# A change to a kernel

A Trainium2 kernel in raw Bass. Each change is traced through the code before it is run; then its result is given, and at the end why.

## The inputs

The reference program's inputs, by name, type and shape:

~~~text
x: float32 [4, 1024, 256]
ctx_768: float32 [4, 64, 192]
L0_xattn_Wq: float32 [256, 256]
L0_xattn_bq: float32 [256]
L0_xattn_Wk: float32 [192, 256]
L0_xattn_bk: float32 [256]
L0_xattn_Wv: float32 [192, 256]
L0_xattn_bv: float32 [256]
L0_ffn_Wg: float32 [8, 256]
L0_ffn_W1: float32 [8, 256, 1024]
L0_ffn_b1: float32 [8, 1024]
L0_ffn_W2: float32 [8, 1024, 256]
L0_ffn_b2: float32 [8, 256]
~~~

## The kernel

This version passes the check below. Parts that the changes do not touch are left out, as marked.

~~~python
from contextlib import ExitStack
import concourse.bass as bass
from concourse import mybir
P = 128
F32 = mybir.dt.float32
F32R = mybir.dt.float32r
BF16 = mybir.dt.bfloat16
I32 = mybir.dt.int32
ALU = mybir.AluOpType
ACT = mybir.ActivationFunctionType
AX = mybir.AxisListType
EPS = 1e-5
# ... lines 13 to 15 left out
def upto(value):
    return max(value, 0) if isinstance(value, int) else value
def xattn_moe(nc, x, ctx_in, Wq, bq, Wk, bk, Wv, bv, Wg, W1, b1, W2, b2, out):
    B, S, D = x.shape
    T = B * S
    KEYS, CD = ctx_in.shape[1:]
    E, _, H = W1.shape
    C = int(round(TOP_K * T * CAP_RATIO / E))
    TILES = T // P
    PAIRS = TILES // 2
    PB = PAIRS // B
    KD = D // P
    HC = H // P
    CR = CD - P
# ... lines 30 to 33 left out
    SLOTS = ST * P
    UNITS = E * UE
# ... lines 36 to 41 stand in the diff
            return stack.enter_context(nc.sbuf_tensor(name, shape, dt))
        def sem(name):
# ... lines 44 to 50 stand in the diff
        zeros = sb("zeros", [P, ROW])
        b1_sb = sb("b1_sb", [E * HC, P])
        b1T = sb("b1T", [P, E * HC])
# ... lines 54 to 64 left out
        def tmp(name, shape, dt=F32):
            return early.enter_context(nc.sbuf_tensor(name, shape, dt))
# ... lines 67 to 71 left out
        before = tmp("before", [P, P], BF16)
        ones_bf = tmp("ones_bf", [P, P], BF16)
        ones = tmp("ones", [P, P])
        mean_w = tmp("mean_w", [P, P])
        minus_half = tmp("minus_half", [P, 2])
# ... lines 77 to 98 stand in the diff
        var1 = tmp("var1", [P, 2, 2])
        rstd1 = tmp("rstd1", [P, 2, 2])
        score = tmp("score", [P, 2, 2, KEYS])
        nmax = tmp("nmax", [P, 2, 2])
        prob = tmp("prob", [P, 2, 2, KEYS])
# ... lines 104 to 110 stand in the diff
        nmean2 = tmp("nmean2", [P, 2, 2])
# ... lines 112 to 123 stand in the diff
        choice = tmp("choice", [P, TOP_K, TILES])
        hot = tmp("hot", [P, TOP_K, TILES, E], BF16)
        rest = tmp("rest", [P, TILES, E])
# ... lines 127 to 146 left out
        h_hi = [sb(f"h_hi{i}", [P, HC, UT * P], F32R) for i in range(2)]
        h_lo = [sb(f"h_lo{i}", [P, HC, UT * P], F32R) for i in range(2)]
# ... lines 149 to 169 stand in the diff
        route = sem("route")
        counts_made = sem("counts_made")
        hot_made, hot_free = sem("hot_made"), sem("hot_free")
        table_made, slots_ready = sem("table_made"), sem("slots_ready")
        w1_in, w2_in = sem("w1_in"), sem("w2_in")
        b2_in = [sem("b2_in0"), sem("b2_in1")]
        w1_hi_made, w1_lo_made, w2_hi_made, w2_lo_made = sem("w1_hi_made"), sem("w1_lo_made"), sem("w2_hi_made"), sem("w2_lo_made")
        rows_in = [sem(f"rows_in{i}") for i in range(3)]
        unit_token_made, gate_copied = sem("unit_token_made"), sem("gate_copied")
        turned, in_hi_made, in_lo_made = sem("turned"), sem("in_hi_made"), sem("in_lo_made")
        up_made, gelu_made, h_hi_made, h_lo_made = sem("up_made"), sem("gelu_made"), sem("h_hi_made"), sem("h_lo_made")
# ... lines 181 to 187 stand in the diff
            if isinstance(i, int):
                return view[i]
            names = "abc"[:len(view.shape) - 1]
            return view[bass.ds(i, 1)].rearrange(f"o {' '.join(names)} -> (o {names[0]}) {' '.join(names[1:])}")
        def cols(ap, start, size):
# ... lines 193 to 204 stand in the diff
                    step(it, u, False)
            for u in range(BODY):
                step(UNITS // BODY - 1, u, True)
# ... lines 208 to 210 left out
            return (UT - 1) * P + tile_rows(u, UT - 1)
        block = stack.enter_context(nc.Block())
# ... lines 213 to 234 stand in the diff
                sp.dma_start(w2_raw[:], one(w2_view, e)).then_inc(w2_in, 16)
# ... lines 236 to 258 stand in the diff
            def step3(it, u, last):
                e = 2 * it + u // UE
                if last and u >= UE:
                    return
                if u % UE == 0:
                    sp.wait_ge(w1_hi_made, 4 * e + 4)
                    sp.wait_ge(w1_lo_made, 4 * e + 4)
                    load_w1(e + 1)
                    sp.wait_ge(w2_hi_made, 4 * e + 4)
                    sp.wait_ge(w2_lo_made, 4 * e + 4)
                    load_w2(e + 1)
                    sp.wait_ge(y_summed, UT * UE * e + 1)
                    load_b2(e + 1, (u // UE + 1) % 2)
            steps_of_part3(sp, step3)
            sp.wait_ge(y_added, 16 * (UT * UNITS + 1))
        @block.gpsimd
        def _(pool):
            n = 0
            def const(ins):
                nonlocal n
# ... lines 279 to 284 stand in the diff
            const(pool.memset(minus_half[:], -0.5))
            const(pool.iota(iota_slot[:], [[1, P]], base=0, channel_multiplier=0, **small))
# ... lines 287 to 292 left out
            pool.wait_ge(zeroed, 4)
            const(pool.affine_select(out=scan_keep[:], in_=scan_keep[:], compare_op=ALU.is_gt, fill=0.0, base=0, pattern=[[0, TOP_K * E], [1, TILES]], channel_multiplier=0))
# ... lines 295 to 300 stand in the diff
                    pool.wait_ge(score_scaled, upto(pair - 1))
                    pool.sem_inc(pool_waits, 1)
# ... lines 303 to 324 stand in the diff
                for b in range(4):
                    pool.wait_ge(w1_hi_made, 4 * e + b + 1)
                    pool.tensor_tensor(w1l[:, b], raw[:, b], w1h[:, b].bitcast(F32), ALU.subtract).then_inc(w1_lo_made, 1)
            def w2_low(e, par):
                w2h, w2l, raw = (a[:].rearrange("p (b c) d -> p b (c d)", b=4) for a in (w2_hi[par], w2_lo[par], w2_raw))
                for b in range(4):
                    pool.wait_ge(w2_hi_made, 4 * e + b + 1)
                    pool.tensor_tensor(w2l[:, b], raw[:, b], w2h[:, b].bitcast(F32), ALU.subtract).then_inc(w2_lo_made, 1)
# ... lines 333 to 336 left out
            def gather(it, u):
                ring, index = u % 3, u % BODY
                unit = BODY * it + u
                pool.tensor_copy(unit_token[:, index], cols(slot_token, UT * unit, UT)).then_inc(unit_token_made, 1)
                pool.wait_ge(unit_token_made, unit + 1)
                pool.sem_inc(pool_waits, 1)
                for j in range(UT):
                    n_rows = tile_rows(u, j)
                    pool.indirect_dma_start(
# ... lines 346 to 356 stand in the diff
            def step3(it, u, last):
# ... lines 358 to 369 left out
                for j in range(UT):
# ... lines 371 to 373 left out
                    pool.sem_inc(pool_waits, 1)
# ... lines 375 to 379 left out
        @block.scalar
# ... lines 381 to 386 stand in the diff
                    act.wait_ge(pT_made, upto(pair - 2))
                    act.wait_ge(pinv_made, upto(pair - 2))
# ... lines 389 to 414 stand in the diff
                act.copy(w1h[:, b], raw[:, b]).then_inc(w1_hi_made, 1)
            def w2_high(e, par, b):
                w2h, raw = (a[:].rearrange("p (b c) d -> p b (c d)", b=4) for a in (w2_hi[par], w2_raw))
                act.copy(w2h[:, b], raw[:, b]).then_inc(w2_hi_made, 1)
# ... lines 419 to 424 left out
            def input_high(it, u):
                unit, N = BODY * it + u, unit_cols(u)
                for k in range(KD):
                    act.wait_ge(turned, unit + 1)
                    act.wait_ge(up_made, upto(HC * (unit - 1) + 1))
                    act.copy(in_hi[u % 2][:, k, 0:N], ps_turn[k][:, 0:N]).then_inc(in_hi_made, 1)
            def gelu(it, u, c):
                unit, N = BODY * it + u, unit_cols(u)
                e, chunk = 2 * it + u // UE, HC * u + c
                n = HC * unit + c
                act.wait_ge(up_made, n + 2)
# ... lines 436 to 442 stand in the diff
            input_high(0, 1)
# ... lines 444 to 462 left out
        def _(dve):
            for begun in (y_summed, y_ready):
                dve.sem_inc(begun, 1)
            dve.memset(zeros[:], 0.0).then_inc(zeroed, 1)
            dve.memset(ones[:], 1.0).then_inc(zeroed, 1)
# ... lines 468 to 470 left out
            dve.memset(mean_w[:], 1.0 / D).then_inc(zeroed, 1)
            dve.memset(gathered[:], 0.0).then_inc(zeroed, 1)
            done = 0
            def prep(ins):
# ... lines 475 to 519 stand in the diff
                    dve.sem_inc(dve_waits, 1)
# ... lines 521 to 570 stand in the diff
                nonlocal n
                n += 1
                ins.then_inc(route, 1)
# ... lines 574 to 580 stand in the diff
                then(dve.tensor_tensor(same[:], left[:], wide(best[:, k]), ALU.is_equal))
                then(dve.tensor_tensor(same[:], same[:], iota_e8[:], ALU.mult))
                then(dve.tensor_reduce(choice[:, k], same[:], AX.X, ALU.min))
# ... lines 584 to 619 left out
            def input_low(it, u):
                unit, N, ring = BODY * it + u, unit_cols(u), u % 3
# ... lines 622 to 645 left out
            def step3(it, u, last):
# ... lines 647 to 654 left out
                for j in range(UT):
                    m, tile = tile_rows(u, j), UT * unit + j
                    dve.wait_ge(down_made, tile + 2)
                    dve.tensor_tensor(y_sum[0:m, j], ps_y[j][0:m, 0:D], b2_wide[0:m, par], ALU.add).then_inc(y_summed, 1)
                    dve.wait_ge(y_summed, tile + 2)
                    dve.tensor_scalar(y_out[0:m, j], y_sum[0:m, j], gate_of[0:m, u % 3, j:j + 1], None, ALU.mult).then_inc(y_ready, 1)
            steps_of_part3(dve, step3)
        @block.tensor
        def _(pe):
# ... lines 664 to 670 stand in the diff
                ins = pe.transpose(bank[0][0:CR, B * KEYS + n * P:B * KEYS + (n + 1) * P], ctx_sb[:, n, P:CD], ident[:])
            ins.then_inc(prep_pe, 1)
            for i in range(KD):
# ... lines 674 to 710 stand in the diff
                    for k in range(KD):
                        for t in range(2):
# ... lines 713 to 761 stand in the diff
            for k in range(TOP_K):
                half = slice(k * E * TILES, (k + 1) * E * TILES)
# ... lines 764 to 774 left out
            def turn(it, u):
                unit, ring = BODY * it + u, u % 3
# ... lines 777 to 783 left out
            def up(it, u):
# ... lines 785 to 790 left out
                for c in range(HC):
                    chunk, cut = HC * u + c, slice(c * P, (c + 1) * P)
                    to = ps_up[chunk % 3][:, 0:N]
# ... lines 794 to 800 left out
            def down(it, u):
# ... lines 802 to 806 left out
                for j in range(UT):
                    m = tile_rows(u, j)
                    to = ps_y[j][0:m, 0:D]
# ... lines 810 to 829 left out
def kernel(**inputs):
# ... lines 831 to 840 left out
    B, S, D = inputs["x"].shape
# ... lines 842 to 845 left out
~~~

## The check

Each version is built for the chip and then run in the instruction-level simulator with its race detector on. The run must end, and the outputs must be finite and agree with the reference within bounds. A version can fail by a data race, a semaphore race, a deadlock, NaN or inf, wrong values, a read of memory that it has not written, or a refusal by the build. The simulator fills memory that was never written with NaN and refuses most reads of bytes that still belong to an earlier tile.

## Change 1, to the kernel above

~~~diff
--- before.py
+++ after.py
@@ -36,6 +36,7 @@
     BODY = 2 * UE
     ROW = D + E
     NT = E * ST
+    KG = KEYS + E
     assert KD == 2 and PB == 4 and ST % UT == 0 and UE == 3 and KEYS == 64 and P < CD <= 2 * P and TILES % 2 == 0
     with ExitStack() as stack:
         def sb(name, shape, dt=F32):
@@ -44,7 +45,7 @@
             return stack.enter_context(nc.semaphore(name))
         rows_dram = nc.dram_tensor("rows_scratch", (T + P, ROW), F32).ap()
         bank = [stack.enter_context(nc.psum_tensor(f"bank{i}", [P, 512], F32)) for i in range(8)]
-        ps_xT, ps_score, ps_pT, ps_att, ps_x2T, ps_logit = bank[0:6]
+        ps_xT, ps_score, ps_pT, ps_att = bank[0], bank[1], bank[2], bank[3:5]
         ps_prefix, ps_total, ps_table = bank[5], bank[6], bank[7]
         ps_up, ps_turn, ps_y = bank[0:3], bank[3:5], bank[5:8]
         ident = sb("ident", [P, P])
@@ -77,22 +78,27 @@
         scan_keep = tmp("scan_keep", [P, TOP_K * E, TILES])
         wq_sb = tmp("wq_sb", [P, KD, D])
         wk_sb = tmp("wk_sb", [P, 2, D])
-        wv_sb = tmp("wv_sb", [P, 2, D])
+        wv_sb = tmp("wv_sb", [P, 2, ROW])
         ctx_sb = tmp("ctx_sb", [P, 2, CD])
         ctxT = tmp("ctxT", [P, 2, B * KEYS])
         bq_sb = tmp("bq_sb", [P, KD])
         bk_sb = tmp("bk_sb", [P, KD])
         bq_wide = tmp("bq_wide", [P, KD, P])
-        bv_sb = tmp("bv_sb", [KEYS, D])
+        bv_col = tmp("bv_col", [P, KD])
+        bv_wide = tmp("bv_wide", [P, KD, KEYS])
+        bv_sb = tmp("bv_sb", [KEYS, ROW])
         wqT = tmp("wqT", [P, KD, D])
+        wvT = tmp("wvT", [P, KD, CD])
         keyT = tmp("keyT", [P, KD, B * KEYS])
         a_raw = tmp("a_raw", [P, KD, B * KEYS])
-        a_sb = tmp("a_sb", [P, KD, B * KEYS])
+        a_sb = tmp("a_sb", [P, KD, B, KG])
         c_sb = tmp("c_sb", [P, B * KEYS])
-        v_sb = tmp("v_sb", [KEYS, B, D])
+        v_sb = tmp("v_sb", [KEYS, B, ROW])
         wg_sb = tmp("wg_sb", [E, D])
+        wg_mean = tmp("wg_mean", [E, 2])
+        wg_mid = tmp("wg_mid", [E, D])
         wgT = tmp("wgT", [P, KD, E])
-        x_sb = tmp("x_sb", [P, 4, 2, D])
+        x_sb = tmp("x_sb", [P, 4, 2, ROW])
         xT = tmp("xT", [P, 2, KD, 2 * P])
         stat1 = tmp("stat1", [P, 2, 2, 6])
         mv1 = tmp("mv1", [P, 2, 2, 2])
@@ -104,7 +110,7 @@
         psum_row = tmp("psum_row", [P, 2, 2])
         pinv = tmp("pinv", [P, 2, 2])
         pT = tmp("pT", [KEYS, 2, 2 * P])
-        x1 = tmp("x1", [P, 2, 2, D])
+        x1 = tmp("x1", [P, 2, 2, ROW])
         stat2 = tmp("stat2", [P, 2, 2, 6])
         mv2 = tmp("mv2", [P, 2, 2, 2])
         var2 = tmp("var2", [P, 2, 2])
@@ -112,12 +118,11 @@
         rstd2 = tmp("rstd2", [P, 2, 2])
         shift2 = tmp("shift2", [P, 2, 2])
         rows = tmp("rows", [P, 4, 2, ROW])
-        x2T = tmp("x2T", [P, 2, KD, 2 * P])
-        gmax = tmp("gmax", [P, 2, 2])
-        gsub = tmp("gsub", [P, 2, 2, E])
-        gexp = tmp("gexp", [P, 2, 2, E])
-        gsum = tmp("gsum", [P, 2, 2])
-        ginv = tmp("ginv", [P, 2, 2])
+        gmax = tmp("gmax", [P, 2, 4])
+        gsub = tmp("gsub", [P, 2, 4, E])
+        gexp = tmp("gexp", [P, 2, 4, E])
+        gsum = tmp("gsum", [P, 2, 4])
+        ginv = tmp("ginv", [P, 2, 4])
         gates = tmp("gates", [P, TILES, E])
         best = tmp("best", [P, TOP_K, TILES])
         same = tmp("same", [P, TILES, E])
@@ -149,21 +154,20 @@
         y_sum = sb("y_sum", [P, UT, D])
         y_out = sb("y_out", [P, UT, D])
         attn_in, b1_in, wg_in = sem("attn_in"), sem("b1_in"), sem("wg_in")
-        pad_stored = sem("pad_stored")
         consts = sem("consts")
         zeroed = sem("zeroed")
         prep_pe, prep_dve = sem("prep_pe"), sem("prep_dve")
         pool_waits, act_waits, dve_waits, pe_waits = sem("pool_waits"), sem("act_waits"), sem("dve_waits"), sem("pe_waits")
         x_in = [sem(f"x_in{i}") for i in range(4)]
         xT_made, xT_copied, scores_made, scores_read = sem("xT_made"), sem("xT_copied"), sem("scores_made"), sem("scores_read")
+        xg_copied = sem("xg_copied")
         stats1_made, mv1_made, var1_made, rstd1_made = sem("stats1_made"), sem("mv1_made"), sem("var1_made"), sem("rstd1_made")
         score_scaled = sem("score_scaled")
         probs_made, pT_made, pT_copied, att_made = sem("probs_made"), sem("pT_made"), sem("pT_copied"), sem("att_made")
         pinv_made, x1_made, stats2_made, mv2_made = sem("pinv_made"), sem("x1_made"), sem("stats2_made"), sem("mv2_made")
         var2_made, rstd2_made, shift2_made, rows_made = sem("var2_made"), sem("rstd2_made"), sem("shift2_made"), sem("rows_made")
         x1_stored = [sem(f"x1_stored{i}") for i in range(2)]
-        rows_stored = [sem(f"rows_stored{i}") for i in range(4)]
-        x2T_made, x2T_copied, logits_made = sem("x2T_made"), sem("x2T_copied"), sem("logits_made")
+        rows_stored = [sem(f"rows_stored{i}") for i in range(2)]
         gmax_made, gsub_made, gexp_made, gsum_made, ginv_made, gates_made, rows_gated = (
             sem("gmax_made"), sem("gsub_made"), sem("gexp_made"), sem("gsum_made"), sem("ginv_made"),
             sem("gates_made"), sem("rows_gated"))
@@ -181,7 +185,7 @@
         down_made, y_summed, y_ready, y_added = sem("down_made"), sem("y_summed"), sem("y_ready"), sem("y_added")
         x_pairs = x.rearrange("b s d -> (b s) d").rearrange("(n t p) d -> n p t d", t=2, p=P)
         out_pairs = out[0:T, :].rearrange("(n t p) d -> n p t d", t=2, p=P)
-        rows_pairs = rows_dram[0:T, :].rearrange("(n t p) d -> n p t d", t=2, p=P)
+        rows_batches = rows_dram[0:T, :].rearrange("(n t p) d -> n p t d", t=4, p=P)
         w1_view = W1.rearrange("e (k p) h -> e p k h", p=P)
         w2_view = W2.rearrange("e (c p) d -> e p c d", p=P)
         def one(view, i):
@@ -193,12 +197,16 @@
             return ap[:, start:start + size] if isinstance(start, int) else ap[:, bass.ds(start, size)]
         def steps_of_part1(eng, step):
             for s in range(PB):
-                step(0, s, [s - lag >= 0 for lag in range(4)])
+                step(0, s, [s - lag >= 0 for lag in range(5)])
             with eng.Fori(1, PAIRS // PB) as it:
                 for j in range(PB):
-                    step(it, j, [True] * 4)
-            for s in range(PAIRS, PAIRS + 3):
-                step(PAIRS // PB, s - PAIRS, [s - lag < PAIRS for lag in range(4)])
+                    step(it, j, [True] * 5)
+            for s in range(PAIRS, PAIRS + PB):
+                step(PAIRS // PB, s - PAIRS, [s - lag < PAIRS for lag in range(5)])
+        def gates_due(it, j):
+            return j % 2 == 1 and not (isinstance(it, int) and it == 0)
+        def gate_batch(it, j):
+            return 2 * it + (j - 3) // 2
         def steps_of_part3(eng, step):
             with eng.Fori(0, UNITS // BODY - 1) as it:
                 for u in range(BODY):
@@ -213,22 +221,24 @@
         @block.sync
         def _(sp):
             def load_x(pair, ring):
-                sp.dma_start(x_sb[:, ring], one(x_pairs, pair)).then_inc(x_in[ring], 16)
+                sp.dma_start(x_sb[:, ring, :, 0:D], one(x_pairs, pair)).then_inc(x_in[ring], 16)
             sp.dma_start(ctx_sb[:], ctx_in.rearrange("b k c -> (b k) c").rearrange("(n p) c -> p n c", p=P)).then_inc(attn_in, 16)
             for w, t in ((Wk, wk_sb), (Wv, wv_sb)):
-                sp.dma_start(t[:, 0, :], w[0:P, :]).then_inc(attn_in, 16)
-                sp.dma_start(t[0:CR, 1, :], w[P:CD, :]).then_inc(attn_in, 16)
+                sp.dma_start(t[:, 0, 0:D], w[0:P, :]).then_inc(attn_in, 16)
+                sp.dma_start(t[0:CR, 1, 0:D], w[P:CD, :]).then_inc(attn_in, 16)
             sp.dma_start(wq_sb[:], Wq.rearrange("(k p) h -> p k h", p=P)).then_inc(attn_in, 16)
             with nc.allow_non_contiguous_dma(reason="two columns of 128 biases"):
                 sp.dma_start(bq_sb[:], bq.rearrange("(k p) -> p k", p=P)).then_inc(attn_in, 16)
                 sp.dma_start(bk_sb[:], bk.rearrange("(k p) -> p k", p=P)).then_inc(attn_in, 16)
-            sp.dma_start(bv_sb[:], bv.rearrange("(o d) -> o d", o=1).to_broadcast([KEYS, D])).then_inc(attn_in, 16)
+                sp.dma_start(bv_col[:], bv.rearrange("(k p) -> p k", p=P)).then_inc(attn_in, 16)
+            sp.dma_start(bv_sb[:, 0:D], bv.rearrange("(o d) -> o d", o=1).to_broadcast([KEYS, D])).then_inc(attn_in, 16)
+            sp.dma_start(wg_sb[:], Wg).then_inc(wg_in, 16)
             load_x(0, 0)
-            load_x(1, 1)
-            sp.dma_start(wg_sb[:], Wg).then_inc(wg_in, 16)
             sp.dma_start(b1_sb[:], b1.rearrange("e (c p) -> (e c) p", p=P)).then_inc(b1_in, 16)
             sp.wait_ge(zeroed, 1)
-            sp.dma_start(rows_dram[T:T + P, :], zeros[:]).then_inc(pad_stored, 16)
+            quarter = P // 4
+            for i, stored in enumerate(x1_stored + rows_stored):
+                sp.dma_start(rows_dram[T + i * quarter:T + (i + 1) * quarter, :], zeros[0:quarter, :]).then_inc(stored, 16)
             def load_w1(e):
                 sp.dma_start(w1_raw[:], one(w1_view, e)).then_inc(w1_in, 16)
             def load_w2(e):
@@ -236,23 +246,14 @@
             def load_b2(e, ring):
                 sp.dma_start(b2_wide[:, ring], (b2[e:e + 1] if isinstance(e, int) else b2[bass.ds(e, 1)]).to_broadcast([P, D])).then_inc(b2_in[ring], 16)
             def step1(it, j, on):
-                ahead = j + 2
-                if on[0] and not (isinstance(it, int) and 4 * it + ahead >= PAIRS):
-                    sp.wait_ge(x1_made, upto(4 * it + ahead - 3))
-                    load_x(4 * it + ahead, ahead % 4)
-                if on[1]:
-                    sp.wait_ge(x1_made, 4 * it + j)
-                    sp.dma_start(one(out_pairs, 4 * it + j - 1), x1[:, (j - 1) % 2]).then_inc(x1_stored[(j - 1) % 2], 16)
-                if on[3]:
-                    sp.wait_ge(rows_gated, upto(4 * it + j - 2))
-                    sp.dma_start(one(rows_pairs, 4 * it + j - 3), rows[:, (j - 3) % 4]).then_inc(rows_stored[(j - 3) % 4], 16)
-            for s in range(PB):
-                step1(0, s, [s - lag >= 0 for lag in range(4)])
-            with sp.Fori(1, PAIRS // PB - 1) as it:
-                for j in range(PB):
-                    step1(it, j, [True] * 4)
-            for s in range(PAIRS - PB, PAIRS + 3):
-                step1(s // PB, s % PB, [s - lag < PAIRS for lag in range(4)])
+                pair = 4 * it + j
+                if on[0] and not (isinstance(it, int) and pair == 0):
+                    sp.wait_ge(x1_made, upto(pair - 3))
+                    load_x(pair, j)
+                if on[4]:
+                    sp.wait_ge(x1_made, pair - 3)
+                    sp.dma_start(one(out_pairs, pair - 4), x1[:, j % 2, :, 0:D]).then_inc(x1_stored[j % 2], 16)
+            steps_of_part1(sp, step1)
             load_w1(0)
             load_w2(0)
             load_b2(0, 0)
@@ -279,6 +280,7 @@
                 n += 1
                 ins.then_inc(consts, 1)
             small = dict(allow_small_or_imprecise_dtypes=True)
+            pool.sem_inc(rows_made, 1)
             pool.wait_ge(zeroed, 2)
             pool.dma_start(out[T:T + P, :], zeros[:, 0:D]).then_inc(y_added, 16)
             const(pool.affine_select(out=ident[:], in_=ones[:], compare_op=ALU.is_equal, fill=0.0, base=0, pattern=[[-1, P]], channel_multiplier=1))
@@ -295,6 +297,22 @@
             pool.wait_ge(consts, n)
             def step1(it, j, on):
                 pair = 4 * it + j
+                if on[3]:
+                    r, ring = (j - 3) % 2, (j - 3) % 4
+                    pool.wait_ge(mv2_made, pair - 2)
+                    pool.sem_inc(pool_waits, 1)
+                    pool.tensor_scalar(var2[:, r], mv2[:, r, :, 1], 1.0, EPS, ALU.mult, ALU.add)
+                    pool.tensor_scalar(nmean2[:, r], mv2[:, r, :, 0], -1.0, 0.0, ALU.mult, ALU.add).then_inc(var2_made, 1)
+                    pool.wait_ge(var2_made, pair - 2)
+                    pool.tensor_tensor(rstd2[:, r], var2[:, r], minus_half[:], ALU.pow).then_inc(rstd2_made, 1)
+                    pool.wait_ge(rstd2_made, pair - 2)
+                    pool.tensor_tensor(shift2[:, r], nmean2[:, r], rstd2[:, r], ALU.mult).then_inc(shift2_made, 1)
+                    pool.wait_ge(shift2_made, pair - 2)
+                    pool.wait_ge(rows_stored[ring // 2], 16 * (it + (j - 3) // 4 + 1))
+                    pool.sem_inc(pool_waits, 1)
+                    for t in range(2):
+                        ins = pool.tensor_scalar(rows[:, ring, t], x1[:, r, t], rstd2[:, r, t:t + 1], shift2[:, r, t:t + 1], ALU.mult, ALU.add)
+                    ins.then_inc(rows_made, 1)
                 if on[0]:
                     r = j % 2
                     pool.wait_ge(mv1_made, pair + 1)
@@ -303,22 +321,6 @@
                     pool.tensor_scalar(var1[:, r], mv1[:, r, :, 1], 1.0, EPS, ALU.mult, ALU.add).then_inc(var1_made, 1)
                     pool.wait_ge(var1_made, pair + 1)
                     pool.tensor_tensor(rstd1[:, r], var1[:, r], minus_half[:], ALU.pow).then_inc(rstd1_made, 1)
-                if on[1]:
-                    r, ring = (j - 1) % 2, (j - 1) % 4
-                    pool.wait_ge(mv2_made, pair)
-                    pool.sem_inc(pool_waits, 1)
-                    pool.tensor_scalar(var2[:, r], mv2[:, r, :, 1], 1.0, EPS, ALU.mult, ALU.add)
-                    pool.tensor_scalar(nmean2[:, r], mv2[:, r, :, 0], -1.0, 0.0, ALU.mult, ALU.add).then_inc(var2_made, 1)
-                    pool.wait_ge(var2_made, pair)
-                    pool.tensor_tensor(rstd2[:, r], var2[:, r], minus_half[:], ALU.pow).then_inc(rstd2_made, 1)
-                    pool.wait_ge(rstd2_made, pair)
-                    pool.tensor_tensor(shift2[:, r], nmean2[:, r], rstd2[:, r], ALU.mult).then_inc(shift2_made, 1)
-                    pool.wait_ge(shift2_made, pair)
-                    pool.wait_ge(rows_stored[ring], upto(16 * (it + (j - 1) // 4)))
-                    pool.sem_inc(pool_waits, 1)
-                    for t in range(2):
-                        ins = pool.tensor_scalar(rows[:, ring, t, 0:D], x1[:, r, t], rstd2[:, r, t:t + 1], shift2[:, r, t:t + 1], ALU.mult, ALU.add)
-                    ins.then_inc(rows_made, 1)
             steps_of_part1(pool, step1)
             def w1_low(e, par):
                 w1h, w1l, raw = (a[:].rearrange("p k (b h) -> p (k b) h", b=2) for a in (w1_hi[par], w1_lo[par], w1_raw))
@@ -346,11 +348,10 @@
                         gathered[0:n_rows, ring, j, :], None, rows_dram[:, :],
                         bass.IndirectOffsetOnAxis(ap=unit_token[0:n_rows, index, j:j + 1], axis=0),
                     ).then_inc(rows_in[ring], 16)
-            for ring in range(4):
-                pool.wait_ge(rows_stored[ring], 16 * PAIRS // 4)
             for ring in range(2):
-                pool.wait_ge(x1_stored[ring], 16 * PAIRS // 2)
-            pool.wait_ge(pad_stored, 16)
+                pool.wait_ge(rows_stored[ring], 16 * (PAIRS // 4 + 1))
+            for ring in range(2):
+                pool.wait_ge(x1_stored[ring], 16 * (PAIRS // 2 + 1))
             pool.wait_ge(slots_ready, 1)
             for u in range(3):
                 gather(0, u)
@@ -381,6 +382,14 @@
         def _(act):
             def step1(it, j, on):
                 pair = 4 * it + j
+                if on[2]:
+                    r = j % 2
+                    act.wait_ge(pT_made, upto(pair - 1))
+                    act.wait_ge(att_made, upto(pair - 3))
+                    act.copy(pT[:, r], ps_pT[0:KEYS, 0:2 * P]).then_inc(pT_copied, 1)
+                if on[1]:
+                    act.wait_ge(scores_read, pair)
+                    act.copy(x_sb[:, (j - 1) % 4, :, D:ROW], ps_score[:, 0:2 * KG].rearrange("p (t c) -> p t c", t=2)[:, :, KEYS:KG]).then_inc(xg_copied, 1)
                 if on[1]:
                     r = (j - 1) % 2
                     act.wait_ge(score_scaled, pair)
@@ -389,26 +398,17 @@
                     for t in range(2):
                         ins = act.activation(prob[:, r, t], score[:, r, t], ACT.Exp, bias=nmax[:, r, t:t + 1], accum_out=psum_row[:, r, t:t + 1])
                     ins.then_inc(probs_made, 1)
-                if on[3]:
-                    r = (j - 3) % 2
-                    act.wait_ge(gsub_made, upto(pair - 2))
-                    act.wait_ge(gates_made, upto(pair - 4))
-                    act.activation(gexp[:, r], gsub[:, r], ACT.Exp).then_inc(gexp_made, 1)
+                if gates_due(it, j):
+                    act.wait_ge(gsub_made, gate_batch(it, j))
+                    act.activation(gexp[:, j // 2], gsub[:, j // 2], ACT.Exp).then_inc(gexp_made, 1)
                 if on[0]:
                     r = j % 2
                     act.wait_ge(xT_made, pair + 1)
                     act.wait_ge(scores_made, upto(pair - 1))
                     act.copy(xT[:, r], ps_xT[:].rearrange("p (k t) -> p k t", k=KD)).then_inc(xT_copied, 1)
-                if on[1]:
-                    r = (j - 1) % 2
-                    act.wait_ge(pT_made, pair)
-                    act.wait_ge(att_made, upto(pair - 2))
-                    act.copy(pT[:, r], ps_pT[0:KEYS, 0:2 * P]).then_inc(pT_copied, 1)
-                if on[2]:
-                    r = (j - 2) % 2
-                    act.wait_ge(x2T_made, upto(pair - 1))
-                    act.wait_ge(logits_made, upto(pair - 3))
-                    act.copy(x2T[:, r], ps_x2T[:].rearrange("p (k t) -> p k t", k=KD)).then_inc(x2T_copied, 1)
+                if gates_due(it, j):
+                    act.wait_ge(rows_gated, gate_batch(it, j))
+                    act.dma_start(one(rows_batches, gate_batch(it, j) - 1), rows[:, j - 1:j + 1].rearrange("p n t d -> p (n t) d")).then_inc(rows_stored[j // 2], 16)
             steps_of_part1(act, step1)
             def w1_high(e, par, b):
                 w1h, raw = (a[:].rearrange("p k (b h) -> p (k b) h", b=2) for a in (w1_hi[par], w1_raw))
@@ -436,7 +436,7 @@
                 act.wait_ge(h_lo_made, upto(n - 2))
                 act.sem_inc(act_waits, 1)
                 act.activation(h_f32[:, chunk % 3, 0:N], ps_up[chunk % 3][:, 0:N], ACT.Gelu, bias=cols(b1T, HC * e + c, 1)).then_inc(gelu_made, 1)
-            act.wait_ge(prep_dve, 12)
+            act.wait_ge(prep_dve, 16)
             input_high(0, 0)
             for c in range(HC):
                 gelu(0, 0, c)
@@ -475,45 +475,98 @@
                 nonlocal done
                 done += 1
                 ins.then_inc(prep_dve, 1)
-            dve.wait_ge(attn_in, 16 * 9)
+            dve.wait_ge(attn_in, 16 * 10)
             dve.wait_ge(zeroed, 7)
             for k in range(KD):
                 prep(dve.tensor_scalar(bq_wide[:, k, :], ones[:], bq_sb[:, k:k + 1], None, ALU.mult))
+            for k in range(KD):
+                prep(dve.tensor_scalar(bv_wide[:, k, :], ones[:, 0:KEYS], bv_col[:, k:k + 1], None, ALU.mult))
             dve.wait_ge(prep_pe, 1)
             prep(dve.tensor_copy(ctxT[:, 0, :], bank[0][:, 0:B * KEYS]))
             prep(dve.tensor_copy(ctxT[0:CR, 1, :], bank[0][0:CR, B * KEYS:2 * B * KEYS]))
             dve.wait_ge(prep_pe, 2)
             prep(dve.tensor_copy(wqT[:], bank[1][:].rearrange("p (k i) -> p k i", k=KD)))
             dve.wait_ge(prep_pe, 3)
+            prep(dve.tensor_copy(wvT[:], bank[3][:, 0:KD * CD].rearrange("p (k i) -> p k i", k=KD)))
+            dve.wait_ge(wg_in, 16)
+            prep(dve.tensor_reduce(wg_mean[:, 0:1], wg_sb[:], AX.X, ALU.add))
+            dve.wait_ge(prep_dve, 9)
+            prep(dve.tensor_scalar(wg_mean[:, 1:2], wg_mean[:, 0:1], 1.0 / D, None, ALU.mult))
+            dve.wait_ge(prep_dve, 10)
+            prep(dve.tensor_scalar(wg_mid[:], wg_sb[:], wg_mean[:, 1:2], None, ALU.subtract))
+            dve.wait_ge(prep_pe, 4)
             for k in range(KD):
                 prep(dve.tensor_scalar(keyT[:, k], bank[2][:, k * D:(k + 1) * D], bk_sb[:, k:k + 1], float(D) ** -0.5, ALU.add, ALU.mult))
-            dve.wait_ge(prep_pe, 4)
-            prep(dve.tensor_tensor(v_sb[:, 0:2], bank[3][0:KEYS].rearrange("p (b d) -> p b d", b=2), bv_sb[:].rearrange("p (o d) -> p o d", o=1).to_broadcast([KEYS, 2, D]), ALU.add))
-            prep(dve.tensor_tensor(v_sb[:, 2:4], bank[4][0:KEYS].rearrange("p (b d) -> p b d", b=2), bv_sb[:].rearrange("p (o d) -> p o d", o=1).to_broadcast([KEYS, 2, D]), ALU.add))
             dve.wait_ge(prep_pe, 5)
+            prep(dve.tensor_copy(b1T[:], bank[0][:, 0:E * HC]))
+            g_ps = bank[0][:, E * HC:E * HC + KD * E]
+            prep(dve.tensor_copy(wgT[:], g_ps.rearrange("p (k e) -> p k e", k=KD)))
+            prep(dve.tensor_copy(a_sb[:, :, :, KEYS:KG], g_ps.rearrange("p (k o e) -> p k o e", k=KD, o=1).to_broadcast([P, KD, B, E])))
+            dve.wait_ge(prep_pe, 6)
             prep(dve.tensor_copy(a_raw[:], bank[5][:].rearrange("p (k i) -> p k i", k=KD)))
             prep(dve.tensor_copy(c_sb[:], bank[6][:, 0:B * KEYS]))
-            dve.wait_ge(prep_pe, 6)
-            prep(dve.tensor_copy(b1T[:], bank[0][:, 0:E * HC]))
-            prep(dve.tensor_copy(wgT[:], bank[0][:, E * HC:E * HC + KD * E].rearrange("p (k e) -> p k e", k=KD)))
             dve.wait_ge(prep_pe, 7)
-            dve.wait_ge(prep_dve, 10)
-            prep(dve.tensor_tensor(a_sb[:], a_raw[:], bank[7][:, 0:D].rearrange("p (o i) -> p o i", o=1).to_broadcast([P, KD, D]), ALU.subtract))
-            dve.wait_ge(prep_dve, 14)
+            prep(dve.tensor_copy(wv_sb[:, 0, D:ROW], bank[4][:, 0:E]))
+            prep(dve.tensor_copy(wv_sb[0:CR, 1, D:ROW], bank[4][0:CR, E:2 * E]))
+            prep(dve.tensor_copy(bv_sb[:, D:ROW], bank[4][0:KEYS, 2 * E:3 * E]))
+            dve.wait_ge(prep_pe, 8)
+            dve.wait_ge(prep_dve, 17)
+            for k in range(KD):
+                prep(dve.tensor_tensor(a_sb[:, k, :, 0:KEYS], a_raw[:, k].rearrange("p (b i) -> p b i", b=B), bank[7][:, 0:B * KEYS].rearrange("p (b i) -> p b i", b=B), ALU.subtract))
+            def values():
+                dve.wait_ge(prep_pe, 9)
+                dve.wait_ge(prep_dve, 21)
+                for b in range(B):
+                    prep(dve.tensor_tensor(v_sb[:, b], bank[(5, 6, 7, 3)[b]][0:KEYS, 0:ROW], bv_sb[:], ALU.add))
             def step1(it, j, on):
                 pair = 4 * it + j
                 if on[3]:
-                    r = (j - 3) % 2
-                    logits = ps_logit[:, 0:2 * E].rearrange("p (t e) -> p t e", t=2)
-                    dve.wait_ge(logits_made, upto(pair - 2))
+                    r, ring = (j - 3) % 2, (j - 3) % 4
+                    dve.wait_ge(att_made, pair - 2)
+                    dve.wait_ge(xg_copied, pair - 2)
+                    dve.wait_ge(pinv_made, pair - 2)
+                    dve.wait_ge(x1_stored[r], 16 * (2 * it + (j - 3) // 2 + 1))
+                    dve.wait_ge(rows_made, upto(pair - 3))
+                    for t in range(2):
+                        ins = dve.scalar_tensor_tensor(out=x1[:, r, t], in0=ps_att[t][:, 0:ROW], scalar=pinv[:, r, t:t + 1],
+                                                       in1=x_sb[:, ring, t], op0=ALU.mult, op1=ALU.add)
+                    ins.then_inc(x1_made, 1)
+                    dve.wait_ge(x1_made, pair - 2)
+                    for t in range(2):
+                        ins = dve.bn_stats(stat2[:, r, t], x1[:, r, t, 0:D])
+                    ins.then_inc(stats2_made, 1)
+                    dve.wait_ge(stats2_made, pair - 2)
+                    dve.sem_inc(dve_waits, 1)
+                    for t in range(2):
+                        ins = dve.bn_aggr(mv2[:, r, t], stat2[:, r, t])
+                    ins.then_inc(mv2_made, 1)
+                if gates_due(it, j):
+                    r, batch = j // 2, gate_batch(it, j)
+                    logits = rows[:, j - 1:j + 1, :, D:ROW].rearrange("p n t e -> p (n t) e")
+                    dve.wait_ge(rows_made, pair - 2)
                     dve.tensor_reduce(gmax[:, r], logits, AX.X, ALU.max).then_inc(gmax_made, 1)
-                    dve.wait_ge(gmax_made, upto(pair - 2))
-                    dve.tensor_tensor(gsub[:, r], logits, gmax[:, r].rearrange("p (t o) -> p t o", o=1).to_broadcast([P, 2, E]), ALU.subtract).then_inc(gsub_made, 1)
+                    dve.wait_ge(gmax_made, batch)
+                    dve.tensor_tensor(gsub[:, r], logits, gmax[:, r].rearrange("p (t o) -> p t o", o=1).to_broadcast([P, 4, E]), ALU.subtract).then_inc(gsub_made, 1)
+                if on[2]:
+                    r = j % 2
+                    dve.wait_ge(probs_made, upto(pair - 1))
+                    dve.reciprocal(pinv[:, r], psum_row[:, r]).then_inc(pinv_made, 1)
+                if on[1]:
+                    r, start = (j - 1) % 2, KEYS * it + KEYS * ((j - 1) // 4)
+                    dve.wait_ge(scores_made, pair)
+                    dve.wait_ge(rstd1_made, pair)
+                    dve.wait_ge(probs_made, upto(pair - 2))
+                    for t in range(2):
+                        ins = dve.scalar_tensor_tensor(out=score[:, r, t], in0=ps_score[:, t * KG:t * KG + KEYS], scalar=rstd1[:, r, t:t + 1],
+                                                       in1=cols(c_sb, start, KEYS), op0=ALU.mult, op1=ALU.add)
+                    ins.then_inc(scores_read, 1)
+                    dve.wait_ge(scores_read, pair)
+                    dve.tensor_reduce(nmax[:, r], score[:, r], AX.X, ALU.max, negate=True).then_inc(score_scaled, 1)
                 if on[0]:
                     r, ring = j % 2, j % 4
                     dve.wait_ge(x_in[ring], 16 * (it + 1))
                     for t in range(2):
-                        ins = dve.bn_stats(stat1[:, r, t], x_sb[:, ring, t])
+                        ins = dve.bn_stats(stat1[:, r, t], x_sb[:, ring, t, 0:D])
                     ins.then_inc(stats1_made, 1)
                     dve.wait_ge(stats1_made, pair + 1)
                     dve.wait_ge(var1_made, upto(pair - 1))
@@ -521,50 +574,20 @@
                     for t in range(2):
                         ins = dve.bn_aggr(mv1[:, r, t], stat1[:, r, t])
                     ins.then_inc(mv1_made, 1)
-                if on[3]:
-                    r, ring = (j - 3) % 2, (j - 3) % 4
-                    dve.wait_ge(gexp_made, upto(pair - 2))
+                if gates_due(it, j):
+                    r, batch = j // 2, gate_batch(it, j)
+                    dve.wait_ge(gexp_made, batch)
                     dve.tensor_reduce(gsum[:, r], gexp[:, r], AX.X, ALU.add).then_inc(gsum_made, 1)
-                    dve.wait_ge(gsum_made, upto(pair - 2))
+                    dve.wait_ge(gsum_made, batch)
                     dve.reciprocal(ginv[:, r], gsum[:, r]).then_inc(ginv_made, 1)
-                    dve.wait_ge(ginv_made, upto(pair - 2))
-                    to = gates[:, 2 * (pair - 3):2 * (pair - 3) + 2, :] if isinstance(it, int) else gates[:, bass.ds(2 * (pair - 3), 2), :]
-                    inv = ginv[:, r].rearrange("p (t o) -> p t o", o=1).to_broadcast([P, 2, E])
+                    dve.wait_ge(ginv_made, batch)
+                    first = 4 * (batch - 1)
+                    to = gates[:, first:first + 4, :] if isinstance(it, int) else gates[:, bass.ds(first, 4), :]
+                    inv = ginv[:, r].rearrange("p (t o) -> p t o", o=1).to_broadcast([P, 4, E])
+                    dve.tensor_tensor(rows[:, j - 1:j + 1, :, D:ROW].rearrange("p n t e -> p (n t) e"), gexp[:, r], inv, ALU.mult).then_inc(rows_gated, 1)
                     dve.tensor_tensor(to, gexp[:, r], inv, ALU.mult).then_inc(gates_made, 1)
-                    dve.tensor_tensor(rows[:, ring, :, D:ROW], gexp[:, r], inv, ALU.mult).then_inc(rows_gated, 1)
-                if on[0]:
-                    r = j % 2
-                    dve.wait_ge(scores_made, pair + 1)
-                    dve.wait_ge(rstd1_made, pair + 1)
-                    dve.wait_ge(probs_made, upto(pair - 1))
-                    bias = cols(c_sb, KEYS * it, KEYS)
-                    for t in range(2):
-                        ins = dve.scalar_tensor_tensor(out=score[:, r, t], in0=ps_score[:, t * KEYS:(t + 1) * KEYS], scalar=rstd1[:, r, t:t + 1],
-                                                       in1=bias, op0=ALU.mult, op1=ALU.add)
-                    ins.then_inc(scores_read, 1)
-                    dve.wait_ge(scores_read, pair + 1)
-                    dve.tensor_reduce(nmax[:, r], score[:, r], AX.X, ALU.max, negate=True).then_inc(score_scaled, 1)
-                if on[1]:
-                    r, ring = (j - 1) % 2, (j - 1) % 4
-                    dve.wait_ge(probs_made, pair)
-                    dve.reciprocal(pinv[:, r], psum_row[:, r]).then_inc(pinv_made, 1)
-                    dve.wait_ge(pinv_made, pair)
-                    dve.wait_ge(att_made, pair)
-                    dve.wait_ge(x1_stored[r], upto(16 * (2 * it + (j - 1) // 2)))
-                    dve.wait_ge(rows_made, upto(pair - 2))
-                    for t in range(2):
-                        ins = dve.scalar_tensor_tensor(out=x1[:, r, t], in0=ps_att[:, t * D:(t + 1) * D], scalar=pinv[:, r, t:t + 1],
-                                                       in1=x_sb[:, ring, t], op0=ALU.mult, op1=ALU.add)
-                    ins.then_inc(x1_made, 1)
-                    dve.wait_ge(x1_made, pair)
-                    for t in range(2):
-                        ins = dve.bn_stats(stat2[:, r, t], x1[:, r, t])
-                    ins.then_inc(stats2_made, 1)
-                    dve.wait_ge(stats2_made, pair)
-                    dve.sem_inc(dve_waits, 1)
-                    for t in range(2):
-                        ins = dve.bn_aggr(mv2[:, r, t], stat2[:, r, t])
-                    ins.then_inc(mv2_made, 1)
+                if isinstance(it, int) and it == 0 and j == 1:
+                    values()
             steps_of_part1(dve, step1)
             n = 0
             def then(ins):
@@ -574,7 +597,7 @@
                 dve.wait_ge(route, n)
             def wide(ap):
                 return ap.rearrange("p (t o) -> p t o", o=1).to_broadcast([P, TILES, E])
-            dve.wait_ge(rows_gated, PAIRS)
+            dve.wait_ge(gates_made, PAIRS // 2)
             left = gates
             for k in range(TOP_K):
                 then(dve.tensor_reduce(best[:, k], left[:], AX.X, ALU.max))
@@ -664,7 +687,7 @@
             for begun in (up_made, down_made):
                 pe.sem_inc(begun, 1)
             pe.sem_inc(hot_free, 4)
-            pe.wait_ge(attn_in, 16 * 9)
+            pe.wait_ge(attn_in, 16 * 10)
             pe.wait_ge(consts, 1)
             for n in range(2):
                 pe.transpose(bank[0][:, n * P:(n + 1) * P], ctx_sb[:, n, 0:P], ident[:])
@@ -674,37 +697,68 @@
                 for h in range(KD):
                     ins = pe.transpose(bank[1][:, h * D + i * P:h * D + (i + 1) * P], wq_sb[:, i, h * P:(h + 1) * P], ident[:])
             ins.then_inc(prep_pe, 1)
-            pe.wait_ge(prep_dve, 4)
+            for h in range(KD):
+                pe.transpose(bank[3][:, h * CD:h * CD + P], wv_sb[:, 0, h * P:(h + 1) * P], ident[:])
+                ins = pe.transpose(bank[3][:, h * CD + P:(h + 1) * CD], wv_sb[0:CR, 1, h * P:(h + 1) * P], ident[0:CR, 0:CR])
+            ins.then_inc(prep_pe, 1)
+            pe.wait_ge(prep_dve, 6)
             for h in range(KD):
                 to = bank[2][:, h * D:h * D + B * KEYS]
                 pe.matmul(to, wk_sb[:, 0, h * P:(h + 1) * P], ctxT[:, 0, :], start=True, stop=False)
                 ins = pe.matmul(to, wk_sb[0:CR, 1, h * P:(h + 1) * P], ctxT[0:CR, 1, :], start=False, stop=True)
             ins.then_inc(prep_pe, 1)
-            for b in range(B):
-                to = bank[3 + b // 2][0:KEYS, (b % 2) * D:(b % 2 + 1) * D]
-                pe.matmul(to, ctxT[:, 0, b * KEYS:(b + 1) * KEYS], wv_sb[:, 0, :], start=True, stop=False)
-                ins = pe.matmul(to, ctxT[0:CR, 1, b * KEYS:(b + 1) * KEYS], wv_sb[0:CR, 1, :], start=False, stop=True)
+            pe.wait_ge(b1_in, 16)
+            pe.wait_ge(prep_dve, 11)
+            pe.transpose(bank[0][:, 0:E * HC], b1_sb[:], ident[0:E * HC, 0:E * HC])
+            for k in range(KD):
+                ins = pe.transpose(bank[0][:, E * HC + k * E:E * HC + (k + 1) * E], wg_mid[:, k * P:(k + 1) * P], ident[0:E, 0:E])
             ins.then_inc(prep_pe, 1)
-            pe.wait_ge(prep_dve, 7)
+            pe.wait_ge(prep_dve, 13)
             for i in range(KD):
                 for h in range(KD):
                     pe.matmul(bank[5][:, i * D:(i + 1) * D], wqT[:, h, i * P:(i + 1) * P], keyT[:, h, :], start=(h == 0), stop=(h == KD - 1))
             for h in range(KD):
                 ins = pe.matmul(bank[6][:, 0:B * KEYS], bq_wide[:, h, :], keyT[:, h, :], start=(h == 0), stop=(h == KD - 1))
             ins.then_inc(prep_pe, 1)
-            pe.wait_ge(b1_in, 16)
-            pe.wait_ge(wg_in, 16)
-            pe.transpose(bank[0][:, 0:E * HC], b1_sb[:], ident[0:E * HC, 0:E * HC])
+            pe.wait_ge(prep_dve, 15)
+            for h in range(KD):
+                pe.matmul(bank[4][:, 0:E], wvT[:, h, 0:P], wgT[:, h, :], start=(h == 0), stop=(h == KD - 1))
+            for h in range(KD):
+                pe.matmul(bank[4][0:CR, E:2 * E], wvT[:, h, P:CD], wgT[:, h, :], start=(h == 0), stop=(h == KD - 1))
+            for h in range(KD):
+                ins = pe.matmul(bank[4][0:KEYS, 2 * E:3 * E], bv_wide[:, h, :], wgT[:, h, :], start=(h == 0), stop=(h == KD - 1))
+            ins.then_inc(prep_pe, 1)
+            pe.wait_ge(prep_dve, 17)
             for k in range(KD):
-                ins = pe.transpose(bank[0][:, E * HC + k * E:E * HC + (k + 1) * E], wg_sb[:, k * P:(k + 1) * P], ident[0:E, 0:E])
+                ins = pe.matmul(bank[7][:, 0:B * KEYS], mean_w[:], a_raw[:, k, :], start=(k == 0), stop=(k == KD - 1))
             ins.then_inc(prep_pe, 1)
-            pe.wait_ge(prep_dve, 10)
-            for k in range(KD):
-                ins = pe.matmul(bank[7][:, 0:D], mean_w[:], a_raw[:, k, :], start=(k == 0), stop=(k == KD - 1))
-            ins.then_inc(prep_pe, 1)
-            pe.wait_ge(prep_dve, 14)
+            def values():
+                pe.wait_ge(prep_dve, 23)
+                for b in range(B):
+                    to = bank[(5, 6, 7, 3)[b]][0:KEYS, 0:ROW]
+                    pe.matmul(to, ctxT[:, 0, b * KEYS:(b + 1) * KEYS], wv_sb[:, 0, :], start=True, stop=False)
+                    ins = pe.matmul(to, ctxT[0:CR, 1, b * KEYS:(b + 1) * KEYS], wv_sb[0:CR, 1, :], start=False, stop=True)
+                ins.then_inc(prep_pe, 1)
             def step1(it, j, on):
                 pair = 4 * it + j
+                if on[1]:
+                    r, start = (j - 1) % 2, KG * it + KG * ((j - 1) // 4)
+                    pe.wait_ge(xT_copied, pair)
+                    pe.wait_ge(scores_read, upto(pair - 1))
+                    pe.wait_ge(xg_copied, upto(pair - 1))
+                    for t in range(2):
+                        for k in range(KD):
+                            ins = pe.matmul(ps_score[:, t * KG:(t + 1) * KG], xT[:, r, k, t * P:(t + 1) * P],
+                                            cols(a_sb[:, k].rearrange("p b c -> p (b c)"), start, KG), start=(k == 0), stop=(k == KD - 1))
+                    ins.then_inc(scores_made, 1)
+                if on[2]:
+                    r = j % 2
+                    pe.wait_ge(probs_made, upto(pair - 1))
+                    pe.wait_ge(pT_copied, upto(pair - 2))
+                    pe.sem_inc(pe_waits, 1)
+                    for t in range(2):
+                        ins = pe.transpose(ps_pT[0:KEYS, t * P:(t + 1) * P], prob[:, r, t], ident[:])
+                    ins.then_inc(pT_made, 1)
                 if on[0]:
                     pe.wait_ge(x_in[j % 4], 16 * (it + 1))
                     pe.wait_ge(xT_copied, pair)
@@ -713,49 +767,21 @@
                             at = k * 2 * P + t * P
                             ins = pe.transpose(ps_xT[:, at:at + P], x_sb[:, j % 4, t, k * P:(k + 1) * P], ident[:])
                     ins.then_inc(xT_made, 1)
-                if on[1]:
-                    r = (j - 1) % 2
-                    pe.wait_ge(probs_made, pair)
+                    if isinstance(it, int) and it == 0 and j == 1:
+                        values()
+                if on[2]:
+                    r = j % 2
+                    batch = it + (j - 2) // 4
+                    v = v_sb[:, batch] if isinstance(batch, int) else v_sb[:, bass.ds(batch, 1)].rearrange("p o d -> p (o d)")
+                    if isinstance(it, int) and it == 0 and j == 2:
+                        pe.wait_ge(prep_dve, 27)
                     pe.wait_ge(pT_copied, upto(pair - 1))
+                    pe.wait_ge(x1_made, upto(pair - 2))
                     pe.sem_inc(pe_waits, 1)
                     for t in range(2):
-                        ins = pe.transpose(ps_pT[0:KEYS, t * P:(t + 1) * P], prob[:, r, t], ident[:])
-                    ins.then_inc(pT_made, 1)
-                if on[0]:
-                    r = j % 2
-                    pe.wait_ge(xT_copied, pair + 1)
-                    pe.wait_ge(scores_read, pair)
-                    for t in range(2):
-                        for k in range(KD):
-                            ins = pe.matmul(ps_score[:, t * KEYS:(t + 1) * KEYS], xT[:, r, k, t * P:(t + 1) * P],
-                                            cols(a_sb[:, k], KEYS * it, KEYS), start=(k == 0), stop=(k == KD - 1))
-                    ins.then_inc(scores_made, 1)
-                if on[1]:
-                    r = (j - 1) % 2
-                    batch = it + (j - 1) // 4
-                    v = v_sb[:, batch] if isinstance(batch, int) else v_sb[:, bass.ds(batch, 1)].rearrange("p o d -> p (o d)")
-                    pe.wait_ge(pT_copied, pair)
-                    pe.wait_ge(x1_made, upto(pair - 1))
-                    pe.sem_inc(pe_waits, 1)
-                    for t in range(2):
-                        ins = pe.matmul(ps_att[:, t * D:(t + 1) * D], pT[:, r, t * P:(t + 1) * P], v, start=True, stop=True)
+                        ins = pe.matmul(ps_att[t][:, 0:ROW], pT[:, r, t * P:(t + 1) * P], v, start=True, stop=True)
                     ins.then_inc(att_made, 1)
-                if on[2]:
-                    r, ring = (j - 2) % 2, (j - 2) % 4
-                    pe.wait_ge(rows_made, upto(pair - 1))
-                    pe.wait_ge(x2T_copied, upto(pair - 2))
-                    for k in range(KD):
-                        for t in range(2):
-                            at = k * 2 * P + t * P
-                            ins = pe.transpose(ps_x2T[:, at:at + P], rows[:, ring, t, k * P:(k + 1) * P], ident[:])
-                    ins.then_inc(x2T_made, 1)
-                    pe.wait_ge(x2T_copied, upto(pair - 1))
-                    pe.wait_ge(gsub_made, upto(pair - 2))
-                    for t in range(2):
-                        for k in range(KD):
-                            ins = pe.matmul(ps_logit[:, t * E:(t + 1) * E], x2T[:, r, k, t * P:(t + 1) * P], wgT[:, k, :],
-                                            start=(k == 0), stop=(k == KD - 1))
-                    ins.then_inc(logits_made, 1)
+            pe.wait_ge(prep_dve, 23)
             steps_of_part1(pe, step1)
             pe.wait_ge(route, 11)
             moving = hot[:].rearrange("p k t e -> p k e t")
~~~

### Trace

1. Hunks in order.
- Setup: KG = KEYS+E; ps_att becomes banks 3 and 4, and ps_x2T and ps_logit go.
- Tiles: wv_sb, bv_sb, v_sb, x_sb, x1 widen to ROW. a_sb becomes [P,KD,B,KG]. New are bv_col, bv_wide, wvT, wg_mean, wg_mid. x2T goes and the g* tiles hold 4 tiles.
- Semaphores: pad_stored and the x2T ones go, xg_copied is new, rows_stored has two.
- steps_of_part1 has five lags and an epilogue of 4. gates_due and gate_batch are new.
- sync: load_x without lookahead, pads on four semaphores, x1 stored at lag 4.
- gpsimd: rows made at lag 3 over ROW columns, rows_made pre-incremented, new final waits.
- scalar: xg copy, batched gexp, rows stored by its queue.
- vector and tensor: new prep order, values() at step 1, stages moved to lags 1, 2, 3.

2. Sizes: PB = 4, KD = 2 and KEYS = 64 give D = 256. `PAIRS` columns of a_sb and c_sb use B*KEYS, and the old subtraction of bank[7][:, 0:D] from B*KEYS columns requires B = 4. So PAIRS = 16. `iota_e8` suggests E = 8, giving ROW = 264 and KG = 72. Each matmul of ROW or KG columns fits one bank; KD*CD is at most 512.

3. prep_dve count: bq_wide 1-2, bv_wide 3-4, ctxT 5-6, wqT 7, wvT 8, wg_mean 9-10, wg_mid 11, keyT 12-13, b1T 14, wgT 15, gate columns of a_sb 16, a_raw 17, c_sb 18, wv/bv extensions 19-21, a_sb 22-23, values 24-27. prep_pe: ctx 1, wq 2, wv 3, key 4, b1/wg 5, a and c 6, bank 4 products 7, mean 8, values 9. Tensor waits 6, 11, 13, 15, 17, 23, 27 match their producers. Vector's own waits 9, 10, 17, 21 cover wg_mean[0], wg_mean[1], a_raw, bv_sb. attn_in: 1+2+2+1+2+1+1 = 10 loads, matching `16 * 10`. Scalar's wait of 16 covers b1T at 14.

4. Can a prep bank be overwritten early? Bank 0 is refilled after 11 (ctxT reads were 5-6) and again by step 0 after 23 (reads 14-16). values() uses banks 5, 6, 7, 3 after 23; their reads were 17, 18, 22-23, 8. While vector reads bank 0, tensor writes 5, 6 and then 4. Vector reads values only after prep_pe 9. The first att write to bank 3 waits for prep_dve 27. In bank 4 three accumulation groups run one after another, so a later start clears only finished groups' bits. That closes.

5. Who writes wv_sb[.., D:ROW] and bv_sb[.., D:ROW]? Preps 19-21, before values(). Rows CR.. of half 1 are never read. a_sb gate columns come from 16, before the first scores after 23. c_sb (18) is read by vector without its own wait; scores_made follows tensor's wait for 23, which closes the order.

6. Step numbering: the prologue is s = 0..3, the loop it = 1..3, the epilogue s = 16..19. Lag 4 first holds at s = 4 (pair 0) and last at s = 19 (pair 15).

7. x1_stored: vector at s = 3 waits 16 (pad), at s = 4 `16*(2-2+1)` = 16 on slot 1, at s = 5 32 on slot 0 (pad plus pair 0). Could the pair-0 store's increments stand in for the pad's? It is issued after x1_made 1, which follows the wait for the pad's 16. Pair 2's store likewise follows 32. Total 16*9 matches the final wait. As the Trainium skill's DMA page warns, two in-flight transfers on one semaphore could mix; here no two are in flight together.

8. rows_stored: pair p waits `16*(p//4+1)`. p = 0 waits 16 (pad); p = 4 at s = 7 waits 32, met by the batch stored at s = 5. p = 6 at s = 9 uses semaphore 1, stored at s = 7. The batch store follows rows_gated, then rows_made, then the pad wait. Total 16*5 matches `PAIRS // 4 + 1`.

9. Gate batches: it = 1, j = 1 gives batch 1, slots 0:2, pairs 0-1; rows_made wait 3 with the pre-increment means pairs 0, 1 done. j = 3 gives batch 2, slots 2:4, wait 5, pairs 0..3. it = 4, j = 3 gives batch 8, wait 17 = 1+16. `first` = 0, 4, ..., 28. gates_made reaches 8.

10. Scalar lost its gates_made wait before writing gexp. Is slot j//2 still being read by batch b-2? gsub_made b comes from a later vector instruction than all its readers; the Trainium skill states the VectorE queue is strict FIFO, and each op drains before the next. Closed.

11. Reuse of slots. x1 slot for q = s-3: rows_made at least q means q-1 real rows, covering q-2; it covers mv2 too. x_sb[ring] reload waits x1_made pair-3, the reader of pair-4. The xg write on x_sb is behind that reload through x_in, transposes and scores_read. ps_att: x1_made at least s-2 covers pair s-3. ps_pT: pT_copied s-2. pT slot: att_made s-3. prob and psum_row: pT_made and pinv_made s-2. rstd1: score_scaled pair-1 on gpsimd.

12. Bank 1 now has two readers. Scalar's copy waits `scores_read, pair`, after vector's reads; nmax reads SBUF. Tensor's next scores wait both scores_read and xg_copied. No collision as the PSUM page describes it.

13. Deadlock walk at step s: tensor scores need xT, xg from scalar step s-1. Vector x1 (s-3) needs att from tensor step s-1 and the x1 store of s-5, issued by sync at step s-1. Vector pinv needs probs of s-1; scores follow tensor's first block. Tensor att needs scalar's first block (pT copy) and vector's first block. Scalar exp needs vector's lag-1 block; gexp needs gsub, already earlier. Scalar xT copy needs tensor's transpose, before att. Gpsimd rows need vector's first block, then var1 needs stats. Vector's gate tail needs gexp only. At s = 1 vector's values() needs tensor's, which follows only the transposes. No cycle.

14. Values. wg_mid is Wg minus its mean over D, so x1·wg_mid = (x1-mean)·Wg. Columns D:ROW of x1 are prob·(V·wg_mid)·pinv + x·wg_mid. gpsimd scales by rstd2 and adds shift2, the same number for all experts, which softmax cancels. Vector then overwrites them with gates before the store. Batch starts: `KG*((j-1)//4)` at j = 0 gives it-1, and v uses (j-2)//4; both right for pairs s-1 and s-2. Only fp32 rounding near top-k ties moves.

15. Sync now begins load_w1 after x1_made 16, earlier than the old rows_gated wait. Does w1_raw share early tiles? The declaring lines are left out. Among early tiles, `before` and `hot` serve later routing, and the old loads also preceded that, so overlay on them would already race. No printed line shows an overlay.

16. Space: adds of about 4.7 KiB at most (wvT up to 2048, wg_mid 1024, bv_wide 512, others) against x2T's 4096. Growth is under 1 KiB; the total cannot be formed. Operands: x1's in0 is PSUM with in1 in SBUF; gpsimd touches only SBUF; the rows DMA merges n and t on the free side.

17. Forecast: no fault found. The riskiest new access is scalar's second read of bank 1 into x_sb[.., D:ROW], closed by `act.wait_ge(scores_read, pair)` and `pe.wait_ge(xg_copied, upto(pair - 1))`. Remaining risk lies in the unseen allocation and in routing ties. It should pass.

Verdict before the run: it passes the check (chance of passing: 82 in 100).

### Result

The version passed the check.

## Why change 1 passed

A near version failed with a data race:

~~~text
PsumBankConflict: PSUM bank conflict (core 0): DVE READ(bank1) and the earlier Activation READ(bank1) both use PSUM bank 1, partitions 0-31, and nothing orders them: the earlier instruction is Activation instruction #2 and engine DVE is only synchronized with Activation instructions through #1.
Prior Instruction I-1058 : ACT TensorCopy wait:S[scores_made]>=1 out=[dt.float32@x_sb_set+256:[[2112, 128], [264, 2], [1, 8]]] in=[dt.float32@bank1_set+64:[[512, 128], [72, 2], [1, 8]]]  update:S[xg_copied]++1
[cut]
~~~

From that version to this one:

~~~diff
--- before.py
+++ after.py
@@ -383,7 +383,4 @@
             def step1(it, j, on):
                 pair = 4 * it + j
-                if on[1]:
-                    act.wait_ge(scores_made, pair)
-                    act.copy(x_sb[:, (j - 1) % 4, :, D:ROW], ps_score[:, 0:2 * KG].rearrange("p (t c) -> p t c", t=2)[:, :, KEYS:KG]).then_inc(xg_copied, 1)
                 if on[2]:
                     r = j % 2
@@ -391,4 +388,7 @@
                     act.wait_ge(att_made, upto(pair - 3))
                     act.copy(pT[:, r], ps_pT[0:KEYS, 0:2 * P]).then_inc(pT_copied, 1)
+                if on[1]:
+                    act.wait_ge(scores_read, pair)
+                    act.copy(x_sb[:, (j - 1) % 4, :, D:ROW], ps_score[:, 0:2 * KG].rearrange("p (t c) -> p t c", t=2)[:, :, KEYS:KG]).then_inc(xg_copied, 1)
                 if on[1]:
                     r = (j - 1) % 2
~~~

The riskiest place is PSUM bank 1. Vector reads score columns `ps_score[:, t * KG:t * KG + KEYS]`, and scalar reads the gate columns `KEYS:KG` of the same bank. Here scalar first runs `act.wait_ge(scores_read, pair)`, an increment carried by vector's last read of that pair, so the two reads follow one another. In the other direction, tensor waits `xg_copied, upto(pair - 1)` before the next scores. Vector's next reads wait for `scores_made`, so they also come after the copy.

The near version had `act.wait_ge(scores_made, pair)`, the same signal vector waits for. The message names Activation instruction I-1058, with wait `S[scores_made]>=1`, reading bank1 at +64 in two runs of 8 spaced 72 apart, and a DVE read of bank1 that nothing orders against it. Columns are disjoint, yet the rule goes by bank and 32-partition quadrant. The message enforces this, and the Trainium skill's PSUM page states it for the chip, including ScalarE reads against VectorE reads.

The passing version also puts the copy after the `pT` copy. The changed wait supplies the missing order; the move alone with the old wait was not run. The kernel before the change had only vector reading `ps_score` in the printed part 1.

The trace in hindsight. The forecast was right. Step 12 decided it: it named both readers of bank 1 and closed both directions with `scores_read` and `xg_copied`.

One step is false. Step 13 says tensor's `values()` "follows only the transposes"; at s = 1 the scores block of pair 0 stands before them too, waiting for `xT_copied` 1. That scalar copy comes from step 0, so no cycle follows.

The counts 27 for `prep_dve`, 9 for `prep_pe`, 16*9 and 16*5 recount correctly. The added bytes per partition come to at most 4768, reached at CD = 256, against 4096 removed, which bears out step 16's growth under 1 KiB. The message's strides 264 and 72 confirm ROW and KG.

Step 15 and step 16's total rested on left-out lines. The pass settles the space doubt, and the overlay and routing-tie doubts for the simulator only.

To carry over. When a change gives a PSUM bank and 32-partition quadrant a second reading engine, check that each engine's read is ordered after the other's, directly or through another engine's wait as vector's is here, and not merely after the shared producer, even if both only read and their columns are disjoint.
